# Hand-synchronised cross-attention kernel with image-prompt branch: full five-engine pipeline, one-time setup, software-pipelined batches

A Trainium2 kernel in raw Bass, reviewed for correctness before it was run.

## The reference

~~~python
import numpy as np
import jax
import jax.numpy as jnp
def _softmax(x, axis=-1):
    return jax.nn.softmax(x, axis=axis)
def _gelu(x):
    return jax.nn.gelu(x, approximate=True)
def _silu(x):
    return jax.nn.silu(x)
def _sigmoid(x):
    return jax.nn.sigmoid(x)
def _layernorm(x, axis=-1, eps=1e-05):
    m = jnp.mean(x, axis=axis, keepdims=True)
    v = jnp.var(x, axis=axis, keepdims=True)
    return (x - m) / jnp.sqrt(v + eps)
def _scatter_add(tgt, idx, src, axis=0):
    return tgt.at[idx].add(src)
def _segment_sum(src, seg, n):
    return jax.ops.segment_sum(src, seg, n)
kernel_name = 'mk_xattn_seq_d1_seqx_r4_669047'
def setup_inputs(seed: int=0):
    np.random.seed(seed)
    _w = jnp.asarray
    def _rec_inputs():
        import jax
        import jax.numpy as jnp
        _rk = jax.random.key(seed)
        x = -0.000719 + 1.001 * jax.random.normal(jax.random.fold_in(_rk, 1), (32, 256, 320), jnp.float32)
        _lenS = 256 - jax.random.randint(jax.random.fold_in(_rk, 7), (32,), 0, max(1, 256 // 4) + 1, jnp.int32)
        _lenS2 = 120 - jax.random.randint(jax.random.fold_in(_rk, 8), (32,), 0, max(1, 120 // 4) + 1, jnp.int32)
        _ctx_2048P = jax.random.normal(jax.random.fold_in(_rk, 11), (32, 16, 512), jnp.float32)
        _ctx_2048c = jax.random.dirichlet(jax.random.fold_in(_rk, 511), 0.3 * jnp.ones((16,), jnp.float32), (32, 120))
        _ctx_2048t = jnp.einsum('bsk,bkd->bsd', _ctx_2048c, _ctx_2048P)
        _ctx_2048t = _ctx_2048t * jax.lax.rsqrt(jnp.mean(jnp.square(_ctx_2048t)) + 1e-12) * 0.953939
        ctx_2048 = 0.00257118 + 0.99863 * (_ctx_2048t + 0.3 * jax.random.normal(jax.random.fold_in(_rk, 611), (32, 120, 512), jnp.float32))
        fside_S_0 = jax.random.uniform(jax.random.fold_in(_rk, 12), (256,), jnp.float32, 0.0, 0.999706)
        return (x, ctx_2048, fside_S_0)
    x, ctx_2048, fside_S_0 = _rec_inputs()
    def _L0_xattn_setup():
        import jax, jax.numpy as jnp
        import numpy as np
        HEADS = 20
        NUM_TOKENS = 4
        IP_SCALE = 1.0
        SEM_SCALE = 0.5
        RESCALE = 1.0
        EPS = 1e-12
        def _l2norm(x, axis=-1):
            n = jnp.sqrt(jnp.sum(x * x, axis=axis, keepdims=True))
            return x / jnp.maximum(n, EPS)
        key = jax.random.key(seed)
        ks = jax.random.split(key, 10)
        B, S, C = (2, 256, 320)
        T, E = (81, 512)
        inp = {'hidden_states': jax.random.normal(ks[0], (B, S, C), jnp.float32), 'encoder_hidden_states': jax.random.normal(ks[1], (B, T, E), jnp.float32), 'spatial_mask': jax.random.uniform(ks[2], (S,), jnp.float32), 'W_q': jax.random.normal(ks[3], (C, C), jnp.float32) * C ** (-0.5), 'W_k': jax.random.normal(ks[4], (E, C), jnp.float32) * E ** (-0.5), 'W_v': jax.random.normal(ks[5], (E, C), jnp.float32) * E ** (-0.5), 'W_k_ip': jax.random.normal(ks[6], (E, C), jnp.float32) * E ** (-0.5), 'W_v_ip': jax.random.normal(ks[7], (E, C), jnp.float32) * E ** (-0.5), 'W_out': jax.random.normal(ks[8], (C, C), jnp.float32) * C ** (-0.5), 'b_out': jnp.zeros((C,), jnp.float32)}
        return inp
    _L0_xattn_all = _L0_xattn_setup()
    _L0_xattn_in = {k: v for k, v in _L0_xattn_all.items() if k in ('W_q', 'W_k', 'W_v', 'W_k_ip', 'W_v_ip', 'W_out', 'b_out')}
    del _L0_xattn_all
    return {'x': x, 'ctx_2048': ctx_2048, 'fside_S_0': fside_S_0, 'L0_xattn_W_q': _L0_xattn_in['W_q'], 'L0_xattn_W_k': _L0_xattn_in['W_k'], 'L0_xattn_W_v': _L0_xattn_in['W_v'], 'L0_xattn_W_k_ip': _L0_xattn_in['W_k_ip'], 'L0_xattn_W_v_ip': _L0_xattn_in['W_v_ip'], 'L0_xattn_W_out': _L0_xattn_in['W_out'], 'L0_xattn_b_out': _L0_xattn_in['b_out']}
def reference(x, ctx_2048, fside_S_0, L0_xattn_W_q, L0_xattn_W_k, L0_xattn_W_v, L0_xattn_W_k_ip, L0_xattn_W_v_ip, L0_xattn_W_out, L0_xattn_b_out):
    import jax
    import jax.numpy as jnp
    def _L0_xattn_ref(hidden_states, encoder_hidden_states, spatial_mask, W_q, W_k, W_v, W_k_ip, W_v_ip, W_out, b_out):
        import jax, jax.numpy as jnp
        import numpy as np
        HEADS = 20
        NUM_TOKENS = 4
        IP_SCALE = 1.0
        SEM_SCALE = 0.5
        RESCALE = 1.0
        EPS = 1e-12
        def _l2norm(x, axis=-1):
            n = jnp.sqrt(jnp.sum(x * x, axis=axis, keepdims=True))
            return x / jnp.maximum(n, EPS)
        B, S, C = hidden_states.shape
        H = HEADS
        Dh = C // H
        attn_scale = Dh ** (-0.5)
        residual = hidden_states
        text_ehs = encoder_hidden_states[:, :-NUM_TOKENS]
        ip_ehs = encoder_hidden_states[:, -NUM_TOKENS:]
        def heads(x):
            return x.reshape(B, -1, H, Dh).transpose(0, 2, 1, 3)
        q = heads(hidden_states @ W_q)
        k_t = heads(text_ehs @ W_k)
        v_t = heads(text_ehs @ W_v)
        scores_t = jnp.einsum('bhsd,bhtd->bhst', q, k_t) * attn_scale
        probs_t = jax.nn.softmax(scores_t, axis=-1)
        text_out = jnp.einsum('bhst,bhtd->bhsd', probs_t, v_t)
        text_out = text_out.transpose(0, 2, 1, 3).reshape(B, S, C)
        k_ip = heads(ip_ehs @ W_k_ip)
        v_ip = heads(ip_ehs @ W_v_ip)
        attn_scores = jnp.einsum('bhsd,bhnd->bhsn', q, k_ip) * attn_scale
        qsem = jnp.einsum('bhst,bte->bhse', probs_t, text_ehs)
        qsem = _l2norm(qsem)
        ip_n = _l2norm(ip_ehs)
        sem = jnp.einsum('bhse,bne->bhsn', qsem, ip_n)
        sem = jax.lax.stop_gradient(sem)
        fused = attn_scores + SEM_SCALE * sem
        probs_ip = jax.nn.softmax(fused, axis=-1)
        probs_ip = probs_ip * spatial_mask[None, None, :, None]
        ip_out = jnp.einsum('bhsn,bhnd->bhsd', probs_ip, v_ip)
        ip_out = ip_out.transpose(0, 2, 1, 3).reshape(B, S, C)
        out = text_out + IP_SCALE * ip_out
        out = out @ W_out + b_out
        out = out + residual
        return out / RESCALE
    x = _L0_xattn_ref(x, ctx_2048, fside_S_0, L0_xattn_W_q, L0_xattn_W_k, L0_xattn_W_v, L0_xattn_W_k_ip, L0_xattn_W_v_ip, L0_xattn_W_out, L0_xattn_b_out)
    return x
_drawn_inputs = setup_inputs
def setup_inputs(seed=0):
    import zlib
    import numpy as np
    out = dict(_drawn_inputs(seed))
    spreads = {'L0_xattn_b_out': (0.0, 0.1)}
    factors = {}
    for name, (base, spread) in spreads.items():
        noise = np.random.default_rng([zlib.crc32(name.encode()), seed]).standard_normal(out[name].shape)
        drawn = base * np.exp(spread * noise) if base else spread * noise
        out[name] = jnp.asarray(drawn.astype(out[name].dtype))
    for name, factor in factors.items():
        out[name] = (out[name] * factor).astype(out[name].dtype)
    return out
~~~

## The kernel

A first version; none has passed the check yet.

The kernel computes text attention, the image-prompt (IP) attention with its semantic cosine term, and the output projection with bias and residual, for 32 batches. It works in units of four heads by 128 queries. It gets the squared norm of the averaged context from the Gram matrix of the context, so one product per head yields the row sum, the value output, the IP cosines and the norm terms. Setup loads weights, projects all IP keys and values once and inverts the IP norms. Explicit semaphores then overlap the front, unit and back stages of neighbouring batches on all engines.

~~~python
import concourse.bass as bass
from concourse import mybir
from contextlib import ExitStack
B, S, C = 32, 256, 320
T_ALL, E = 120, 512
N_IP = 4
T = T_ALL - N_IP
H = 20
DH = C // H
SCALE = DH ** -0.5
SEM_SCALE = 0.5
EPS = 1e-12
P = 128
QB = S // P
KC, KE = 3, E // P
ROWS = [P, P, C - 2 * P]
HU = 4
UNITS = H // HU * QB
ALL = B * UNITS
ZW = N_IP + 2 + DH
BLK = ZW + T + ZW
YW = ZW + T
TH = T // 4
FRONT = 5
BACK = 5
def cross_attention(nc, x, xt01, xt2, ctxt, ipt, mask, wq, wk, wv, wki, wvi, wo, bo,
                    ident_c, headmask_c, ipmask_c, out):
    f32 = mybir.dt.float32
    ALU = mybir.AluOpType
    ACT = mybir.ActivationFunctionType
    AX = mybir.AxisListType.X
    ctx = ExitStack()
    with ctx:
        def sb(name, shape, dt=f32):
            return ctx.enter_context(nc.sbuf_tensor(name, shape, dt))
        def ps(name, shape):
            return ctx.enter_context(nc.psum_tensor(name, shape, f32))
        def sem(name):
            return ctx.enter_context(nc.semaphore(name))
        Wq, Wo = sb("Wq", [P, KC, C]), sb("Wo", [P, KC, C])
        Wk, Wv = sb("Wk", [P, KE, C]), sb("Wv", [P, KE, C])
        Wki, Wvi = sb("Wki", [P, KE, C]), sb("Wvi", [P, KE, C])
        ident, ones = sb("ident", [P, P]), sb("ones", [P, P])
        headmask = sb("headmask", [P, P // DH])
        ipmask = sb("ipmask", [H * N_IP, C])
        smask = sb("smask", [P, QB])
        expo = sb("expo", [P, 1])
        ipT, ipT2 = sb("ipT", [P, KE, B * N_IP]), sb("ipT2", [P, KE, B * N_IP])
        ipinv = sb("ipinv", [P, B * N_IP])
        kipT = sb("kipT", [P, KC, B * N_IP])
        vip = sb("vip", [B * N_IP, C])
        xT = [sb(f"xT{i}", [P, KC, S]) for i in range(2)]
        cT = [sb(f"cT{i}", [P, KE, T_ALL]) for i in range(2)]
        xn = [sb(f"xn{i}", [P, QB, C]) for i in range(2)]
        viprep = [sb(f"viprep{i}", [H * N_IP, C]) for i in range(2)]
        qT = [sb(f"qT{i}", [P, KC, S]) for i in range(2)]
        kT = [sb(f"kT{i}", [P, KC, T_ALL]) for i in range(2)]
        kbd = [sb(f"kbd{i}", [P, H, T_ALL]) for i in range(2)]
        rhs = [sb(f"rhs{i}", [T, H // 2, BLK]) for i in range(2)]
        vbd = [sb(f"vbd{i}", [H * N_IP, C]) for i in range(2)]
        rowmax = sb("rowmax", [P, 2, HU])
        shifted = sb("shifted", [P, 2, HU, T_ALL])
        prob = sb("prob", [P, 4, HU, T])
        probT = sb("probT", [T, 2, HU, P])
        yp = sb("yp", [P, 2, HU, T])
        half1 = sb("half1", [P, HU, T // 2])
        yq = [sb(f"yq{i}", [P, QB * H, TH]) for i in range(2)]
        zlo = [sb(f"zlo{i}", [P, QB * H, ZW]) for i in range(2)]
        sip = [sb(f"sip{i}", [P, QB * H, N_IP]) for i in range(2)]
        norm2, floor2, norm2c, rnorm, rl = (sb(n, [P, QB * H]) for n in
                                            ("norm2", "floor2", "norm2c", "rnorm", "rl"))
        cosn = sb("cosn", [P, QB * H, N_IP])
        fused = sb("fused", [P, QB * H, N_IP])
        fmax, fsum, frec, fscale = (sb(n, [P, QB * H]) for n in ("fmax", "fsum", "frec", "fscale"))
        fsh = sb("fsh", [P, QB * H, N_IP])
        fexp = sb("fexp", [P, QB * H, N_IP])
        pip = [sb(f"pip{i}", [P, QB, H * N_IP]) for i in range(2)]
        on = [sb(f"on{i}", [P, QB, C]) for i in range(2)]
        pipT = sb("pipT", [H * N_IP, S])
        oT = sb("oT", [P, KC, S])
        y = [sb(f"y{i}", [P, QB, C]) for i in range(2)]
        scoresP = [ps(f"scoresP{i}", [P, 512]) for i in range(2)]
        transP = ps("transP", [P, 512])
        sharedP = ps("sharedP", [P, 512])
        yP = [ps(f"yP{i}", [P, 2, 512]) for i in range(2)]
        vip_dram = nc.dram_tensor("vip_scratch", (B, N_IP, C), f32, kind="Internal").ap()
        weights_in, consts_in, vip_out = sem("weights_in"), sem("consts_in"), sem("vip_out")
        batch_in = [sem(f"batch_in{i}") for i in range(2)]
        xn_in = [sem(f"xn_in{i}") for i in range(2)]
        vip_in = [sem(f"vip_in{i}") for i in range(2)]
        stored = [sem(f"stored{i}") for i in range(2)]
        preset, ip_squared = sem("preset"), sem("ip_squared")
        ip_norm_mm, ip_k_mm, ip_v_mm = sem("ip_norm_mm"), sem("ip_k_mm"), sem("ip_v_mm")
        ip_floor, ip_inv, kip_ready, vip_ready = (sem("ip_floor"), sem("ip_inv"), sem("kip_ready"),
                                                  sem("vip_ready"))
        scores_mm, max_done, shift_done, exp_done = (sem("scores_mm"), sem("max_done"),
                                                     sem("shift_done"), sem("exp_done"))
        trans_mm, probT_ready, y_mm, yp_done, zlo_done = (sem("trans_mm"), sem("probT_ready"),
                                                          sem("y_mm"), sem("yp_done"), sem("zlo_done"))
        sip_done, half1_done, yq_done = sem("sip_done"), sem("half1_done"), sem("yq_done")
        front_mm, front_free = sem("front_mm"), sem("front_free")
        back_mm, back_free = sem("back_mm"), sem("back_free")
        g_copied, kip_copied, kbd_ready, vbd_ready = (sem("g_copied"), sem("kip_copied"),
                                                      sem("kbd_ready"), sem("vbd_ready"))
        norm2_done, floor_done, rl_done, norm2c_done, rnorm_done, on_done = (
            sem("norm2_done"), sem("floor_done"), sem("rl_done"), sem("norm2c_done"),
            sem("rnorm_done"), sem("on_done"))
        cos_done, fused_done, fmax_done, fsh_done, fexp_done = (
            sem("cos_done"), sem("fused_done"), sem("fmax_done"), sem("fsh_done"), sem("fexp_done"))
        fsum_done, frec_done, fscale_done, pip_done = (sem("fsum_done"), sem("frec_done"),
                                                       sem("fscale_done"), sem("pip_done"))
        block = ctx.enter_context(nc.Block())
        N_WEIGHTS = 16 * 12
        N_CONSTS = 16 * 4
        IP_STEPS = 2
        def wait(eng, s, n):
            if not isinstance(n, int) or n > 0:
                eng.wait_ge(s, n)
        def is_unit(b, u):
            return not isinstance(b, int) or 0 <= UNITS * b + u < ALL
        def is_batch(b):
            return not isinstance(b, int) or 0 <= b < B
        def every_batch(eng, batch):
            for b in (-1, 0, 1):
                batch(b, b % 2, b // 2)
            with eng.Fori(1, B // 2 - 1) as i:
                for par in range(2):
                    batch(i * 2 + par, par, i)
            for b in (B - 2, B - 1, B, B + 1):
                batch(b, b % 2, b // 2)
        def slot(u):
            u %= UNITS
            return slice(u % QB * H + u // QB * HU, u % QB * H + u // QB * HU + HU)
        @block.sync
        def _(sp):
            sp.dma_start(ipT[:], ipt).then_inc(weights_in, 16)
            sp.dma_start(Wki[:], wki.rearrange("(k p) n -> p k n", p=P)).then_inc(weights_in, 16)
            sp.dma_start(Wvi[:], wvi.rearrange("(k p) n -> p k n", p=P)).then_inc(weights_in, 16)
            for w, src in ((Wq, wq), (Wo, wo)):
                sp.dma_start(w[:, 0:2, :], src[0:2 * P, :].rearrange("(k p) n -> p k n", p=P)).then_inc(
                    weights_in, 16)
                sp.dma_start(w[0:ROWS[2], 2, :], src[2 * P:C, :]).then_inc(weights_in, 16)
            sp.dma_start(Wo[ROWS[2]:ROWS[2] + 1, 2, :], bo).then_inc(weights_in, 16)
            sp.dma_start(Wk[:], wk.rearrange("(k p) n -> p k n", p=P)).then_inc(weights_in, 16)
            sp.dma_start(Wv[:], wv.rearrange("(k p) n -> p k n", p=P)).then_inc(weights_in, 16)
            def load_batch(b, par):
                sp.dma_start(xT[par][:, 0:2, :], xt01[b]).then_inc(batch_in[par], 16)
                sp.dma_start(xT[par][0:ROWS[2], 2, :], xt2[b]).then_inc(batch_in[par], 16)
                sp.dma_start(cT[par][:], ctxt[b]).then_inc(batch_in[par], 16)
            load_batch(0, 0)
            sp.wait_ge(vip_ready, 1)
            sp.dma_start(vip_dram.rearrange("b n c -> (b n) c"), vip[:]).then_inc(vip_out, 16)
            sp.wait_ge(vip_out, 16)
            def batch(b, par, pair):
                if is_batch(b + 2):
                    wait(sp, front_mm, FRONT * (b + 1))
                    load_batch(b + 2, par)
                if is_batch(b):
                    wait(sp, vbd_ready, b - 1)
                    sp.dma_start(viprep[par][:], vip_dram[b].unsqueeze(0).broadcast_to(
                        [H, N_IP, C])).then_inc(vip_in[par], 16)
                    wait(sp, back_free, BACK * (b - 1))
                    sp.dma_start(xn[par][:], x[b].rearrange("(q p) c -> p q c", p=P)).then_inc(
                        xn_in[par], 16)
                if is_batch(b - 2):
                    wait(sp, back_free, BACK * (b - 1))
                    sp.dma_start(out[b - 2].rearrange("(q p) c -> p q c", p=P), y[par][:]).then_inc(
                        stored[par], 16)
            every_batch(sp, batch)
            for par in range(2):
                sp.wait_ge(stored[par], 16 * (B // 2))
        @block.tensor
        def _(pe):
            mm, tr = nc.tensor.matmul, nc.tensor.transpose
            pe.wait_ge(preset, 1)
            pe.wait_ge(ip_squared, 1)
            for k in range(KE):
                last = mm(transP[:, 0:B * N_IP], ones[:], ipT2[:, k, :], start=k == 0, stop=k == KE - 1)
            last.then_inc(ip_norm_mm, 1)
            pe.wait_ge(weights_in, N_WEIGHTS)
            for m in range(KC):
                for k in range(KE):
                    last = mm(sharedP[0:ROWS[m], m * P:(m + 1) * P], Wki[:, k, m * P:m * P + ROWS[m]],
                              ipT[:, k, :], start=k == 0, stop=k == KE - 1)
            last.then_inc(ip_k_mm, 1)
            for k in range(KE):
                last = mm(scoresP[0][:, 0:C], ipT[:, k, :], Wvi[:, k, :], start=k == 0, stop=k == KE - 1)
            last.then_inc(ip_v_mm, 1)
            pe.wait_ge(consts_in, N_CONSTS)
            pe.wait_ge(kip_ready, 1)
            pe.wait_ge(vip_ready, 1)
            pe.wait_ge(ip_floor, 1)
            def front(b, par, pair, piece):
                if not is_batch(b):
                    return
                if piece == 0:
                    pe.wait_ge(batch_in[par], 48 * (pair + 1))
                    wait(pe, back_free, BACK * (b - 3) + 3)
                wait(pe, front_free, FRONT * b + piece)
                if piece == 0:
                    for m in range(2):
                        for k in range(KC):
                            last = mm(sharedP[:, m * S:(m + 1) * S], Wq[0:ROWS[k], k, m * P:(m + 1) * P],
                                      xT[par][0:ROWS[k], k, :], start=k == 0, stop=k == KC - 1)
                elif piece == 1:
                    for k in range(KC):
                        last = mm(sharedP[0:ROWS[2], 0:S], Wq[0:ROWS[k], k, 2 * P:C],
                                  xT[par][0:ROWS[k], k, :], start=k == 0, stop=k == KC - 1)
                elif piece == 2:
                    for m in range(KC):
                        for k in range(KE):
                            last = mm(sharedP[0:ROWS[m], m * T:(m + 1) * T],
                                      Wk[:, k, m * P:m * P + ROWS[m]], cT[par][:, k, 0:T],
                                      start=k == 0, stop=k == KE - 1)
                elif piece == 3:
                    for k in range(KE):
                        last = mm(sharedP[0:T, 0:C], cT[par][:, k, 0:T], Wv[:, k, :],
                                  start=k == 0, stop=k == KE - 1)
                else:
                    for k in range(KE):
                        last = mm(sharedP[0:T, 0:T_ALL], cT[par][:, k, 0:T], cT[par][:, k, :],
                                  start=k == 0, stop=k == KE - 1)
                last.then_inc(front_mm, 1)
            def back(b, par, pair, piece):
                if not is_batch(b):
                    return
                if piece in (0, 3) and (not isinstance(b, int) or b + 3 < B):
                    wait(pe, front_free, FRONT * (b + 3 if piece else b + 3))if False else None
                if piece == 0:
                    wait(pe, front_free, FRONT * (b + 2) if not isinstance(b, int) else FRONT * min(b + 2, B))
                    wait(pe, pip_done, b + 1)
                if piece == 3:
                    wait(pe, front_free, FRONT * (b + 4) if not isinstance(b, int) else FRONT * min(b + 4, B))
                wait(pe, back_free, BACK * b + piece)
                if piece == 0:
                    for q in range(QB):
                        last = tr(sharedP[0:H * N_IP, q * P:(q + 1) * P], pip[par][:, q, :], ident[:])
                elif piece in (1, 2):
                    if piece == 1:
                        pe.wait_ge(on_done, b + 1)
                        pe.wait_ge(vbd_ready, b + 1)
                    tiles = (0, 1) if piece == 1 else (2,)
                    for m in tiles:
                        for q in range(QB):
                            at = m % 2 * S + q * P
                            mm(sharedP[0:ROWS[m], at:at + P], on[par][:, q, m * P:m * P + ROWS[m]],
                               ident[:], start=m == tiles[0] and q == 0, stop=False, is_transpose=True,
                               skip_group_check=True)
                    for m in tiles:
                        last = mm(sharedP[0:ROWS[m], m % 2 * S:m % 2 * S + S],
                                  vbd[par][:, m * P:m * P + ROWS[m]], pipT[:], start=False, stop=True,
                                  skip_group_check=True)
                else:
                    q = piece - 3
                    for m in range(KC):
                        rows = ROWS[m] + (m == KC - 1)
                        last = mm(sharedP[:, 0:C], oT[0:rows, m, q * P:(q + 1) * P], Wo[0:rows, m, :],
                                  start=m == 0, stop=m == KC - 1)
                last.then_inc(back_mm, 1)
            def scores(b, par, u):
                if not is_unit(b, u):
                    return
                g, q = u // QB, u % QB
                m = g // 2
                if u == 0:
                    pe.wait_ge(kbd_ready, b + 1)
                    pe.wait_ge(front_free, FRONT * b + 2)
                wait(pe, shift_done, UNITS * b + u - 1)
                mm(scoresP[u % 2][:, 0:HU * T_ALL], qT[par][0:ROWS[m], m, q * P:(q + 1) * P],
                   kbd[par][0:ROWS[m], g * HU:(g + 1) * HU, :], start=True, stop=True).then_inc(scores_mm, 1)
            def transposes(b, par, u):
                if not is_unit(b, u):
                    return
                pe.wait_ge(exp_done, UNITS * b + u + 1)
                wait(pe, probT_ready, UNITS * b + u)
                for h in range(HU):
                    last = tr(transP[0:T, h * P:(h + 1) * P], prob[:, (2 * par + u) % 4, h, :], ident[:])
                last.then_inc(trans_mm, 1)
            def products(b, par, u):
                if not is_unit(b, u):
                    return
                if u == 0:
                    pe.wait_ge(front_free, FRONT * (b + 1))
                pe.wait_ge(probT_ready, UNITS * b + u + 1)
                wait(pe, yp_done, UNITS * b + u - 1)
                wait(pe, zlo_done, UNITS * b + u - 1)
                for h in range(HU):
                    r = h % 2
                    last = mm(yP[u % 2][:, h // 2, r * YW:(r + 1) * YW], probT[:, u % 2, h, :],
                              rhs[par][:, u // QB * 2 + h // 2, r * ZW:r * ZW + YW], start=True, stop=True)
                last.then_inc(y_mm, 1)
            SLOTS = {(0, 0): (back, -2, 0), (0, 1): (back, -2, 1), (1, 0): (back, -2, 2),
                     (1, 1): (front, 1, 0), (2, 0): (front, 1, 1), (2, 1): (front, 1, 2),
                     (3, 0): (front, 1, 3), (3, 1): (front, 1, 4),
                     (4, 1): (back, -2, 3), (5, 1): (back, -2, 4)}
            def batch(b, par, pair):
                def shared(u, k):
                    if (u, k) in SLOTS:
                        what, off, piece = SLOTS[u, k]
                        what(b + off, (par + off) % 2, pair + (par + off) // 2, piece)
                for u in range(UNITS):
                    shared(u, 0)
                    if u + 2 < UNITS:
                        scores(b, par, u + 2)
                    else:
                        scores(b + 1, 1 - par, u + 2 - UNITS)
                    transposes(b, par, u)
                    shared(u, 1)
                    if u:
                        products(b, par, u - 1)
                    else:
                        products(b - 1, 1 - par, UNITS - 1)
            every_batch(pe, batch)
        @block.scalar
        def _(act):
            copy = nc.scalar.copy
            act.dma_start(ident[:], ident_c).then_inc(consts_in, 16)
            act.dma_start(headmask[:], headmask_c).then_inc(consts_in, 16)
            act.dma_start(ipmask[:], ipmask_c).then_inc(consts_in, 16)
            act.dma_start(smask[:], mask).then_inc(consts_in, 16)
            act.wait_ge(ip_k_mm, 1)
            act.wait_ge(preset, 1)
            copy(kipT[:, 0:2, :], sharedP[:, 0:2 * P].rearrange("p (m n) -> p m n", m=2))
            copy(kipT[0:ROWS[2], 2, :], sharedP[0:ROWS[2], 2 * P:3 * P]).then_inc(kip_ready, 1)
            act.wait_ge(ip_v_mm, 1)
            copy(vip[:], scoresP[0][:, 0:C]).then_inc(vip_ready, 1)
            def front(b, par, pair, piece):
                if not is_batch(b):
                    return
                act.wait_ge(front_mm, FRONT * b + piece + 1)
                if piece == 0:
                    wait(act, scores_mm, UNITS * (b - 1))
                    copy(qT[par][:, 0:2, :], sharedP[:, 0:2 * S].rearrange("p (m s) -> p m s", m=2)
                         ).then_inc(front_free, 1)
                elif piece == 1:
                    copy(qT[par][0:ROWS[2], 2, :], sharedP[0:ROWS[2], 0:S]).then_inc(front_free, 1)
                elif piece == 2:
                    wait(act, kbd_ready, b - 1)
                    copy(kT[par][:, 0:2, 0:T], sharedP[:, 0:2 * T].rearrange("p (m t) -> p m t", m=2))
                    copy(kT[par][0:ROWS[2], 2, 0:T], sharedP[0:ROWS[2], 2 * T:3 * T]).then_inc(front_free, 1)
                elif piece == 3:
                    wait(act, y_mm, UNITS * (b - 1))
                    for r in range(2):
                        at = r * YW + ZW - DH
                        last = copy(rhs[par][:, :, at:at + DH],
                                    sharedP[0:T, 0:C].rearrange("p (j r d) -> p r j d", r=2, d=DH)[:, r])
                    last.then_inc(front_free, 1)
                else:
                    copy(rhs[par][:, :, ZW:YW], sharedP[0:T, 0:T].unsqueeze(1).broadcast_to(
                        [T, H // 2, T])).then_inc(g_copied, 1)
            def back(b, par, pair, piece):
                if not is_batch(b):
                    return
                act.wait_ge(back_mm, BACK * b + piece + 1)
                if piece == 0:
                    copy(pipT[:], sharedP[0:H * N_IP, 0:S]).then_inc(back_free, 1)
                elif piece == 1:
                    copy(oT[:, 0:2, :], sharedP[:, 0:2 * S].rearrange("p (m s) -> p m s", m=2)
                         ).then_inc(back_free, 1)
                else:
                    copy(oT[0:ROWS[2], 2, :], sharedP[0:ROWS[2], 0:S]).then_inc(back_free, 1)
            def evac_trans(b, par, u):
                if not is_unit(b, u):
                    return
                act.wait_ge(trans_mm, UNITS * b + u + 1)
                wait(act, y_mm, UNITS * b + u - 1)
                copy(probT[:, u % 2, :, :], transP[0:T, :].rearrange("t (h s) -> t h s", h=HU)
                     ).then_inc(probT_ready, 1)
            def exp_unit(b, par, u):
                if not is_unit(b, u):
                    return
                act.wait_ge(shift_done, UNITS * b + u + 1)
                wait(act, yp_done, UNITS * b + u - 3)
                nc.scalar.activation(prob[:, (2 * par + u) % 4, :, :], shifted[:, u % 2, :, 0:T], ACT.Exp,
                                     scale=SCALE).then_inc(exp_done, 1)
            def evac_zlo(b, par, u):
                if not is_unit(b, u):
                    return
                act.wait_ge(yp_done, UNITS * b + u + 1)
                if u == 0:
                    wait(act, cos_done, b - 1)
                    wait(act, on_done, b - 1)
                z = yP[u % 2][:, :, 0:2 * YW]
                for r in range(2):
                    at = r * (YW + T)
                    dst = zlo[par][:, slot(u), :].rearrange("p (k r) z -> p r k z", r=2)[:, r]
                    last = copy(dst, z[:, :, at:at + ZW])
                last.then_inc(zlo_done, 1)
            SLOTS = {(0, 0): (back, -2, 0), (0, 1): (back, -2, 1), (1, 0): (back, -2, 2),
                     (1, 1): (front, 1, 0), (2, 0): (front, 1, 1), (2, 1): (front, 1, 2),
                     (3, 0): (front, 1, 3), (3, 1): (front, 1, 4)}
            def batch(b, par, pair):
                def shared(u, k):
                    if (u, k) in SLOTS:
                        what, off, piece = SLOTS[u, k]
                        what(b + off, (par + off) % 2, pair + (par + off) // 2, piece)
                for u in range(UNITS):
                    shared(u, 0)
                    evac_trans(b, par, u)
                    shared(u, 1)
                    if u + 1 < UNITS:
                        exp_unit(b, par, u + 1)
                    else:
                        exp_unit(b + 1, 1 - par, 0)
                    if u >= 2:
                        evac_zlo(b, par, u - 2)
                    else:
                        evac_zlo(b - 1, 1 - par, u - 2 + UNITS)
                    if u == 8 and is_batch(b - 1):
                        act.wait_ge(fsh_done, b)
                        wait(act, pip_done, b - 1)
                        nc.scalar.activation(fexp[:], fsh[:], ACT.Exp).then_inc(fexp_done, 1)
            every_batch(act, batch)
        @block.vector
        def _(dve):
            v = nc.vector
            v.memset(ones[:], 1.0)
            v.memset(kipT[:], 0.0)
            for i in range(2):
                v.memset(kT[i][:], 0.0)
                v.memset(rhs[i][:], 0.0)
            v.memset(oT[:], 1.0).then_inc(preset, 1)
            dve.wait_ge(preset, 1)
            for i in range(2):
                for r in range(2):
                    at = r * (YW + 0) + N_IP
                    v.memset(rhs[i][:, :, at:at + 1], 1.0)
            dve.wait_ge(weights_in, N_WEIGHTS)
            v.tensor_tensor(ipT2[:], ipT[:], ipT[:], ALU.mult).then_inc(ip_squared, 1)
            dve.wait_ge(ip_norm_mm, 1)
            v.tensor_scalar(ipinv[:], transP[:, 0:B * N_IP], EPS * EPS, 1.0 / SEM_SCALE ** 2,
                            ALU.max, ALU.mult).then_inc(ip_floor, 1)
            dve.wait_ge(consts_in, N_CONSTS)
            def softmax_shift(b, par, u):
                if not is_unit(b, u):
                    return
                sc = scoresP[u % 2][:, 0:HU * T_ALL].rearrange("p (h t) -> p h t", h=HU)
                dve.wait_ge(scores_mm, UNITS * b + u + 1)
                v.tensor_reduce(rowmax[:, u % 2, :], sc[:, :, 0:T], AX, ALU.max).then_inc(max_done, 1)
                dve.wait_ge(max_done, UNITS * b + u + 1)
                wait(dve, exp_done, UNITS * b + u - 1)
                wait(dve, sip_done, UNITS * b + u - 1)
                v.tensor_tensor(shifted[:, u % 2, :, :], sc, rowmax[:, u % 2, :].unsqueeze(2).broadcast_to(
                    [P, HU, T_ALL]), ALU.subtract).then_inc(shift_done, 1)
            def y_times_p(b, par, u):
                if not is_unit(b, u):
                    return
                dve.wait_ge(y_mm, UNITS * b + u + 1)
                wait(dve, half1_done, UNITS * b + u - 1)
                yv = yP[u % 2][:, :, ZW:ZW + 2 * T].rearrange("p k (r t) -> p k r t", r=2)
                v.tensor_tensor(yp[:, u % 2, :, :].rearrange("p (k r) t -> p k r t", r=2), yv,
                                prob[:, (2 * par + u) % 4, :, :].rearrange("p (k r) t -> p k r t", r=2),
                                ALU.mult).then_inc(yp_done, 1)
            def z_columns(b, par):
                if not is_batch(b):
                    return
                dve.wait_ge(g_copied, b + 1)
                if isinstance(b, int) and b == 0:
                    dve.wait_ge(ip_inv, 1)
                for r in range(2):
                    at = r * YW
                    last = v.tensor_tensor(
                        rhs[par][:, :, at:at + N_IP],
                        sharedP[0:T, T:T_ALL].unsqueeze(1).broadcast_to([T, H // 2, N_IP]),
                        ipinv[0:T, bass.ds(b * N_IP, N_IP)].unsqueeze(1).broadcast_to([T, H // 2, N_IP]),
                        ALU.mult)
                last.then_inc(front_free, 1)
            def norms(b, par):
                if not is_batch(b):
                    return
                dve.wait_ge(yq_done, UNITS * (b + 1))
                dve.wait_ge(zlo_done, UNITS * (b + 1))
                z = zlo[par]
                v.tensor_reduce(norm2[:], yq[par][:], AX, ALU.add).then_inc(norm2_done, 1)
                v.scalar_tensor_tensor(floor2[:], z[:, :, N_IP], EPS * EPS, z[:, :, N_IP], ALU.mult,
                                       ALU.mult).then_inc(floor_done, 1)
                v.reciprocal(rl[:], z[:, :, N_IP]).then_inc(rl_done, 1)
                dve.wait_ge(norm2_done, b + 1)
                dve.wait_ge(floor_done, b + 1)
                wait(dve, rnorm_done, b)
                v.tensor_tensor(norm2c[:], norm2[:], floor2[:], ALU.max).then_inc(norm2c_done, 1)
                dve.wait_ge(rl_done, b + 1)
                wait(dve, back_mm, BACK * (b - 1))
                v.tensor_tensor(on[par][:].rearrange("p q (h d) -> p (q h) d", d=DH), z[:, :, ZW - DH:ZW],
                                rl[:].unsqueeze(2).broadcast_to([P, QB * H, DH]), ALU.mult).then_inc(on_done, 1)
            def per_head(t):
                return t[:].unsqueeze(2).broadcast_to([P, QB * H, N_IP])
            def ip_scores(b, par):
                if not is_batch(b):
                    return
                dve.wait_ge(rnorm_done, b + 1)
                v.tensor_tensor(cosn[:], zlo[par][:, :, 0:N_IP], per_head(rnorm), ALU.mult).then_inc(cos_done, 1)
                dve.wait_ge(cos_done, b + 1)
                dve.wait_ge(sip_done, UNITS * (b + 1))
                v.scalar_tensor_tensor(fused[:], sip[par][:], SCALE, cosn[:], ALU.mult,
                                       ALU.add).then_inc(fused_done, 1)
                dve.wait_ge(fused_done, b + 1)
                v.tensor_reduce(fmax[:], fused[:], AX, ALU.max).then_inc(fmax_done, 1)
                dve.wait_ge(fmax_done, b + 1)
                wait(dve, fexp_done, b)
                v.tensor_tensor(fsh[:], fused[:], per_head(fmax), ALU.subtract).then_inc(fsh_done, 1)
            def ip_probs(b, par):
                if not is_batch(b):
                    return
                dve.wait_ge(fexp_done, b + 1)
                v.tensor_reduce(fsum[:], fexp[:], AX, ALU.add).then_inc(fsum_done, 1)
                dve.wait_ge(fsum_done, b + 1)
                v.reciprocal(frec[:], fsum[:]).then_inc(frec_done, 1)
                dve.wait_ge(frec_done, b + 1)
                v.tensor_tensor(fscale[:].rearrange("p (q h) -> p q h", q=QB),
                                frec[:].rearrange("p (q h) -> p q h", q=QB),
                                smask[:].unsqueeze(2).broadcast_to([P, QB, H]), ALU.mult).then_inc(fscale_done, 1)
                dve.wait_ge(fscale_done, b + 1)
                wait(dve, back_mm, BACK * (b - 1))
                v.tensor_tensor(pip[par][:].rearrange("p q (h n) -> p (q h) n", n=N_IP), fexp[:],
                                per_head(fscale), ALU.mult).then_inc(pip_done, 1)
            def output(b, par, pair, q):
                if not is_batch(b):
                    return
                dve.wait_ge(back_mm, BACK * b + 4 + q)
                if q == 0:
                    dve.wait_ge(xn_in[par], 16 * (pair + 1))
                    wait(dve, stored[par], 16 * pair)
                v.tensor_tensor(y[par][:, q, :], sharedP[:, 0:C], xn[par][:, q, :], ALU.add).then_inc(back_free, 1)
            def batch(b, par, pair):
                for u in range(UNITS):
                    if u in (5, 6):
                        output(b - 2, par, pair - 1, u - 5)
                    if u >= 2:
                        y_times_p(b, par, u - 2)
                    else:
                        y_times_p(b - 1, 1 - par, u - 2 + UNITS)
                    if u + 1 < UNITS:
                        softmax_shift(b, par, u + 1)
                    else:
                        softmax_shift(b + 1, 1 - par, 0)
                    if u == 3:
                        z_columns(b + 1, 1 - par)
                        norms(b - 1, 1 - par)
                    if u == 8:
                        ip_scores(b - 1, 1 - par)
                    if u == 9:
                        ip_probs(b - 1, 1 - par)
            every_batch(dve, batch)
        @block.gpsimd
        def _(pool):
            g = nc.gpsimd
            g.memset(expo[:], -0.5).then_inc(preset, 1)
            pool.wait_ge(preset, 2)
            pool.wait_ge(ip_floor, 1)
            g.tensor_tensor(ipinv[:], ipinv[:], expo[:].broadcast_to([P, B * N_IP]), ALU.pow).then_inc(ip_inv, 1)
            pool.wait_ge(consts_in, N_CONSTS)
            pool.wait_ge(kip_ready, 1)
            def ip_columns(b, par, u):
                if not is_unit(b, u):
                    return
                pool.wait_ge(shift_done, UNITS * b + u + 1)
                if u == 0:
                    wait(pool, fused_done, b - 1)
                g.tensor_copy(sip[par][:, slot(u), :], shifted[:, u % 2, :, T:T_ALL]).then_inc(sip_done, 1)
            def halve(b, par, u):
                if not is_unit(b, u):
                    return
                pool.wait_ge(yp_done, UNITS * b + u + 1)
                wait(pool, yq_done, UNITS * b + u)
                g.tensor_tensor(half1[:], yp[:, u % 2, :, 0:T // 2], yp[:, u % 2, :, T // 2:T],
                                ALU.add).then_inc(half1_done, 1)
                pool.wait_ge(half1_done, UNITS * b + u + 1)
                if u == 0:
                    wait(pool, norm2_done, b - 1)
                g.tensor_tensor(yq[par][:, slot(u), :], half1[:, :, 0:TH], half1[:, :, TH:2 * TH],
                                ALU.add).then_inc(yq_done, 1)
            def k_blocks(b, par, m):
                if not is_batch(b):
                    return
                rows, heads = ROWS[m], ROWS[m] // DH
                if m == 0:
                    pool.wait_ge(front_free, FRONT * b + 3)
                    g.tensor_copy(kT[par][:, :, T:T_ALL], kipT[:, :, bass.ds(b * N_IP, N_IP)]).then_inc(
                        kip_copied, 1)
                    pool.wait_ge(kip_copied, b + 1)
                    wait(pool, scores_mm, UNITS * (b - 1))
                last = g.tensor_tensor(
                    kbd[par][0:rows, m * (P // DH):m * (P // DH) + heads, :],
                    kT[par][0:rows, m, :].unsqueeze(1).broadcast_to([rows, heads, T_ALL]),
                    headmask[0:rows, 0:heads].unsqueeze(2).broadcast_to([rows, heads, T_ALL]), ALU.mult)
                if m == KC - 1:
                    last.then_inc(kbd_ready, 1)
            def vip_blocks(b, par, pair):
                if not is_batch(b):
                    return
                pool.wait_ge(vip_in[par], 16 * (pair + 1))
                wait(pool, back_mm, BACK * (b - 1) - 2)
                g.tensor_tensor(vbd[par][:], viprep[par][:], ipmask[:], ALU.mult).then_inc(vbd_ready, 1)
            def batch(b, par, pair):
                for u in range(UNITS):
                    if u + 1 < UNITS:
                        ip_columns(b, par, u + 1)
                    else:
                        ip_columns(b + 1, 1 - par, 0)
                    if u >= 2:
                        halve(b, par, u - 2)
                    else:
                        halve(b - 1, 1 - par, u - 2 + UNITS)
                    if u in (3, 4):
                        for m in ((0,), (1, 2))[u - 3]:
                            k_blocks(b + 1, 1 - par, m)
                    if u == 5 and is_batch(b - 1):
                        pool.wait_ge(norm2c_done, b)
                        wait(pool, cos_done, b - 1)
                        g.tensor_tensor(rnorm[:], norm2c[:], expo[:].broadcast_to([P, QB * H]),
                                        ALU.pow).then_inc(rnorm_done, 1)
                    if u == 8:
                        vip_blocks(b - 1, 1 - par, pair - 1 + par)
            every_batch(pool, batch)
def kernel(**inputs):
    import numpy as np
    import concourse.bacc as bacc
    from concourse.bass_utils import run_bass_kernel_spmd
    f = {k: np.asarray(a) for k, a in inputs.items()}
    x, c = f["x"], f["ctx_2048"]
    xt = x.transpose(0, 2, 1)
    ct = c.transpose(0, 2, 1).reshape(B, KE, P, T_ALL)
    ip = c[:, T:, :].reshape(B * N_IP, KE, P)
    heads_of_rows = np.arange(P) // DH
    arrays = {
        "x": x,
        "xt01": xt[:, :2 * P].reshape(B, 2, P, S).transpose(0, 2, 1, 3),
        "xt2": xt[:, 2 * P:],
        "ctxt": ct.transpose(0, 2, 1, 3),
        "ipt": ip.transpose(2, 1, 0),
        "mask": f["fside_S_0"].reshape(QB, P).T,
        "wq": f["L0_xattn_W_q"], "wk": f["L0_xattn_W_k"], "wv": f["L0_xattn_W_v"],
        "wki": f["L0_xattn_W_k_ip"], "wvi": f["L0_xattn_W_v_ip"], "wo": f["L0_xattn_W_out"],
        "bo": f["L0_xattn_b_out"].reshape(1, C),
        "ident": np.eye(P, dtype=np.float32),
        "headmask": (heads_of_rows[:, None] == np.arange(P // DH)[None]).astype(np.float32),
        "ipmask": (np.arange(H * N_IP)[:, None] // N_IP == np.arange(C)[None] // DH).astype(np.float32),
    }
    nc = bacc.Bacc("TRN2", target_bir_lowering=False, num_devices=1)
    ins, args = {}, []
    for name, a in arrays.items():
        a = np.ascontiguousarray(a)
        ins[f"in_{name}"] = a
        args.append(nc.dram_tensor(f"in_{name}", a.shape, mybir.dt.from_np(a.dtype), kind="ExternalInput").ap())
    args.append(nc.dram_tensor("out_y", (B, S, C), mybir.dt.float32, kind="ExternalOutput").ap())
    cross_attention(nc, *args)
    r = run_bass_kernel_spmd(nc, [ins], core_ids=[0])
    return r.results[0]["out_y"]
~~~

## The check

The check is the build for the chip, then a run in the instruction-level simulator with its race detector on. The run must end, and the outputs must be finite and agree with the reference within bounds. The ways it can end:

A. it passes
B. a data race: two accesses to the same memory (SBUF, PSUM or DRAM) that nothing orders, a PSUM bank conflict among them
C. a semaphore race: a wait that different increments can meet, or an increment or clear that is not ordered with a wait and can change what the wait sees
D. deadlock or hang: instructions wait on each other for ever, whether the build finds the cycle, the simulator stops, or the run times out
E. NaN or inf turns up in an output or on the way
F. wrong values: finite, but they differ from the reference by more than the check allows
G. a read of memory that was never written or still holds another tile's data, or an access out of bounds
H. the build refuses the kernel: no space, an operand or instruction that the hardware rules do not allow, or a check of the builder such as low-precision accumulation
I. the chip stops the program with an error

## The review, before the run

**Setup semaphores, the highest risk.**

`weights_in` is incremented only in the sync block, by 16 per DMA:
- `ipT`, `Wki` and `Wvi` make 3.
- The loop over `(Wq, wq), (Wo, wo)` issues two each, which brings the count to 7.
- The bias row `Wo[ROWS[2]:ROWS[2] + 1, 2, :]` makes 8.
- `Wk` and `Wv` make 10.

The most it can reach is 160. The constant is `N_WEIGHTS = 16 * 12`, which is 192. Both `dve.wait_ge(weights_in, N_WEIGHTS)` and `pe.wait_ge(weights_in, N_WEIGHTS)` ask for 192. The `load_batch` DMAs increment `batch_in`, and the ACT loads increment `consts_in`, so nothing supplies the missing 32.

The consequences engine by engine:
- VectorE stops before `ip_squared`.
- TensorE stops at `pe.wait_ge(ip_squared, 1)`.
- ScalarE stops at `ip_k_mm`.
- GpSimd stops at `ip_floor`.
- SP issues `load_batch(0, 0)` and stops at `vip_ready`.

No engine can free another, so no batch starts. This place deserves the least trust.

`consts_in` is right: four DMAs against `16 * 4`.

**`preset`.** VectorE increments it after the `oT` memset, and GpSimd increments it after the tiny `expo` memset. Nothing orders the two. PE, ACT and VectorE wait for 1, which for PE and VectorE either increment can meet.

GpSimd's will normally come first. Then `dve.wait_ge(preset, 1)` does not prove that `v.memset(rhs[i][:], 0.0)` finished before the ones columns are written. This is a real semaphore ambiguity, and it happens earlier in time than the stall. A strict detector that stops at once could report it first.

**Other shared semaphores.** `front_free` (ACT four times, VectorE once) and `back_free` (ACT three times, VectorE twice) also have two writers. Each increment is chained through `front_mm`, `back_mm` or `g_copied`, so their order is fixed.

**PSUM.** 2 + 1 + 1 + 4 banks make exactly 8.
- `sharedP` is handed over by `front_free` and `back_free`.
- `transP` is handed over by `probT_ready`.
- `yP` is rewritten only after `yp_done` and `zlo_done`. The ACT read of `yP` waits for `yp_done`, so it does not meet the VectorE read.
- In back pieces 1 and 2 only the first fp32 transpose has start set. Later transposes land on cleared bits in other columns, and the `vbd` product then accumulates. This agrees with the Trainium skill's "PSUM — Partial Sum Buffer", where start clears the written-bits of the whole bank in the touched quadrants and not the data.

**SBUF.** The buffers sum to about 153 KiB per partition, which fits.

**Layouts.** `BLK` = 160 and `YW` = 138.
- Even heads read columns 0–137 and odd heads read 22–159.
- The z part of an odd head lands at 254–275 of `yP`, which matches `r * (YW + T)`.
- The y columns are 22–253, which matches `ZW:ZW + 2 * T`.
- The ones columns at 4 and 142 match `z[:, :, N_IP]`.

**Loop bounds.** `Fori(1, 15)` covers batches 2–29, and the Python calls cover −1 to 1 and 30 to 33. `b + 2` reaches 31 at most inside the loop.

**Numerics.** Row maxima are subtracted before both exponentials. `ipinv` is (4·|ip|²)^-0.5 = 0.5/|ip|, which carries `SEM_SCALE`. `rnorm` is floored by EPS² times the squared row sum.

**Uninitialised reads.** Rows 64–127 of `kT` and `kipT` chunk 2 are preset to zero. Row 64 of `oT` is preset to 1 for the bias.

**Build doubts.** The `viprep` load pairs an [80, 320] destination with a [20, 4, 320] broadcast source. `pow` is also used in a GpSimd `tensor_tensor`. Either might be refused, but nothing shown says so.

The choice is between the early ambiguity on `preset` and the unreachable count of 192. The stall holds under any timing and any detector policy.

Chances: A 1%, B 5%, C 29%, D 49%, E 1%, F 1%, G 2%, H 11%, I 1%.

Forecast: D.

## The result

The version failed with a semaphore race.

~~~text
SemaphoreRace: DVE (I-2461) increments semaphore 111:preset from 1 to 2 and is not ordered after PE (I-199)'s wait for it >= 1, which can be met by Pool (I-3358) (incremented it to 1) and also by this update: on hardware the wait may pass after either.
~~~

## The repair

A later version passed the same check. Against the failing version:

~~~diff
--- before.py
+++ after.py
@@ -45,6 +45,7 @@
         ipmask = sb("ipmask", [H * N_IP, C])
         smask = sb("smask", [P, QB])
         expo = sb("expo", [P, 1])
+        scale_c = sb("scale_c", [P, 1])
         ipT, ipT2 = sb("ipT", [P, KE, B * N_IP]), sb("ipT2", [P, KE, B * N_IP])
         ipinv = sb("ipinv", [P, B * N_IP])
         kipT = sb("kipT", [P, KC, B * N_IP])
@@ -54,7 +55,7 @@
         xn = [sb(f"xn{i}", [P, QB, C]) for i in range(2)]
         viprep = [sb(f"viprep{i}", [H * N_IP, C]) for i in range(2)]
         qT = [sb(f"qT{i}", [P, KC, S]) for i in range(2)]
-        kT = [sb(f"kT{i}", [P, KC, T_ALL]) for i in range(2)]
+        kT = [sb(f"kT{i}", [P, KC, T]) for i in range(2)]
         kbd = [sb(f"kbd{i}", [P, H, T_ALL]) for i in range(2)]
         rhs = [sb(f"rhs{i}", [T, H // 2, BLK]) for i in range(2)]
         vbd = [sb(f"vbd{i}", [H * N_IP, C]) for i in range(2)]
@@ -89,7 +90,7 @@
         xn_in = [sem(f"xn_in{i}") for i in range(2)]
         vip_in = [sem(f"vip_in{i}") for i in range(2)]
         stored = [sem(f"stored{i}") for i in range(2)]
-        preset, ip_squared = sem("preset"), sem("ip_squared")
+        preset, expo_set, ip_squared = sem("preset"), sem("expo_set"), sem("ip_squared")
         ip_norm_mm, ip_k_mm, ip_v_mm = sem("ip_norm_mm"), sem("ip_k_mm"), sem("ip_v_mm")
         ip_floor, ip_inv, kip_ready, vip_ready = (sem("ip_floor"), sem("ip_inv"), sem("kip_ready"),
                                                   sem("vip_ready"))
@@ -100,8 +101,7 @@
         sip_done, half1_done, yq_done = sem("sip_done"), sem("half1_done"), sem("yq_done")
         front_mm, front_free = sem("front_mm"), sem("front_free")
         back_mm, back_free = sem("back_mm"), sem("back_free")
-        g_copied, kip_copied, kbd_ready, vbd_ready = (sem("g_copied"), sem("kip_copied"),
-                                                      sem("kbd_ready"), sem("vbd_ready"))
+        g_copied, kbd_ready, vbd_ready = sem("g_copied"), sem("kbd_ready"), sem("vbd_ready")
         norm2_done, floor_done, rl_done, norm2c_done, rnorm_done, on_done = (
             sem("norm2_done"), sem("floor_done"), sem("rl_done"), sem("norm2c_done"),
             sem("rnorm_done"), sem("on_done"))
@@ -110,7 +110,7 @@
         fsum_done, frec_done, fscale_done, pip_done = (sem("fsum_done"), sem("frec_done"),
                                                        sem("fscale_done"), sem("pip_done"))
         block = ctx.enter_context(nc.Block())
-        N_WEIGHTS = 16 * 12
+        N_WEIGHTS = 16 * 10
         N_CONSTS = 16 * 4
         IP_STEPS = 2
         def wait(eng, s, n):
@@ -224,13 +224,11 @@
             def back(b, par, pair, piece):
                 if not is_batch(b):
                     return
-                if piece in (0, 3) and (not isinstance(b, int) or b + 3 < B):
-                    wait(pe, front_free, FRONT * (b + 3 if piece else b + 3))if False else None
+                if piece in (0, 3):
+                    n = b + 3 if piece == 0 else b + 4
+                    pe.wait_ge(front_free, FRONT * (min(n, B) if isinstance(n, int) else n))
                 if piece == 0:
-                    wait(pe, front_free, FRONT * (b + 2) if not isinstance(b, int) else FRONT * min(b + 2, B))
-                    wait(pe, pip_done, b + 1)
-                if piece == 3:
-                    wait(pe, front_free, FRONT * (b + 4) if not isinstance(b, int) else FRONT * min(b + 4, B))
+                    pe.wait_ge(pip_done, b + 1)
                 wait(pe, back_free, BACK * b + piece)
                 if piece == 0:
                     for q in range(QB):
@@ -241,15 +239,14 @@
                         pe.wait_ge(vbd_ready, b + 1)
                     tiles = (0, 1) if piece == 1 else (2,)
                     for m in tiles:
+                        mm(sharedP[0:ROWS[m], m % 2 * S:m % 2 * S + S], vbd[par][:, m * P:m * P + ROWS[m]],
+                           pipT[:], start=m == tiles[0], stop=False, skip_group_check=True)
+                    for m in tiles:
                         for q in range(QB):
                             at = m % 2 * S + q * P
-                            mm(sharedP[0:ROWS[m], at:at + P], on[par][:, q, m * P:m * P + ROWS[m]],
-                               ident[:], start=m == tiles[0] and q == 0, stop=False, is_transpose=True,
-                               skip_group_check=True)
-                    for m in tiles:
-                        last = mm(sharedP[0:ROWS[m], m % 2 * S:m % 2 * S + S],
-                                  vbd[par][:, m * P:m * P + ROWS[m]], pipT[:], start=False, stop=True,
-                                  skip_group_check=True)
+                            last = mm(sharedP[0:ROWS[m], at:at + P], on[par][:, q, m * P:m * P + ROWS[m]],
+                                      ident[:], start=False, stop=True, is_transpose=True,
+                                      skip_group_check=True)
                 else:
                     q = piece - 3
                     for m in range(KC):
@@ -336,8 +333,8 @@
                     copy(qT[par][0:ROWS[2], 2, :], sharedP[0:ROWS[2], 0:S]).then_inc(front_free, 1)
                 elif piece == 2:
                     wait(act, kbd_ready, b - 1)
-                    copy(kT[par][:, 0:2, 0:T], sharedP[:, 0:2 * T].rearrange("p (m t) -> p m t", m=2))
-                    copy(kT[par][0:ROWS[2], 2, 0:T], sharedP[0:ROWS[2], 2 * T:3 * T]).then_inc(front_free, 1)
+                    copy(kT[par][:, 0:2, :], sharedP[:, 0:2 * T].rearrange("p (m t) -> p m t", m=2))
+                    copy(kT[par][0:ROWS[2], 2, :], sharedP[0:ROWS[2], 2 * T:3 * T]).then_inc(front_free, 1)
                 elif piece == 3:
                     wait(act, y_mm, UNITS * (b - 1))
                     for r in range(2):
@@ -415,9 +412,7 @@
         def _(dve):
             v = nc.vector
             v.memset(ones[:], 1.0)
-            v.memset(kipT[:], 0.0)
             for i in range(2):
-                v.memset(kT[i][:], 0.0)
                 v.memset(rhs[i][:], 0.0)
             v.memset(oT[:], 1.0).then_inc(preset, 1)
             dve.wait_ge(preset, 1)
@@ -492,8 +487,7 @@
                 v.tensor_tensor(cosn[:], zlo[par][:, :, 0:N_IP], per_head(rnorm), ALU.mult).then_inc(cos_done, 1)
                 dve.wait_ge(cos_done, b + 1)
                 dve.wait_ge(sip_done, UNITS * (b + 1))
-                v.scalar_tensor_tensor(fused[:], sip[par][:], SCALE, cosn[:], ALU.mult,
-                                       ALU.add).then_inc(fused_done, 1)
+                v.tensor_tensor(fused[:], sip[par][:], cosn[:], ALU.add).then_inc(fused_done, 1)
                 dve.wait_ge(fused_done, b + 1)
                 v.tensor_reduce(fmax[:], fused[:], AX, ALU.max).then_inc(fmax_done, 1)
                 dve.wait_ge(fmax_done, b + 1)
@@ -545,8 +539,9 @@
         @block.gpsimd
         def _(pool):
             g = nc.gpsimd
-            g.memset(expo[:], -0.5).then_inc(preset, 1)
-            pool.wait_ge(preset, 2)
+            g.memset(scale_c[:], SCALE)
+            g.memset(expo[:], -0.5).then_inc(expo_set, 1)
+            pool.wait_ge(expo_set, 1)
             pool.wait_ge(ip_floor, 1)
             g.tensor_tensor(ipinv[:], ipinv[:], expo[:].broadcast_to([P, B * N_IP]), ALU.pow).then_inc(ip_inv, 1)
             pool.wait_ge(consts_in, N_CONSTS)
@@ -557,7 +552,8 @@
                 pool.wait_ge(shift_done, UNITS * b + u + 1)
                 if u == 0:
                     wait(pool, fused_done, b - 1)
-                g.tensor_copy(sip[par][:, slot(u), :], shifted[:, u % 2, :, T:T_ALL]).then_inc(sip_done, 1)
+                g.tensor_tensor(sip[par][:, slot(u), :], shifted[:, u % 2, :, T:T_ALL],
+                                scale_c[:].unsqueeze(2).broadcast_to([P, HU, N_IP]), ALU.mult).then_inc(sip_done, 1)
             def halve(b, par, u):
                 if not is_unit(b, u):
                     return
@@ -576,21 +572,22 @@
                 rows, heads = ROWS[m], ROWS[m] // DH
                 if m == 0:
                     pool.wait_ge(front_free, FRONT * b + 3)
-                    g.tensor_copy(kT[par][:, :, T:T_ALL], kipT[:, :, bass.ds(b * N_IP, N_IP)]).then_inc(
-                        kip_copied, 1)
-                    pool.wait_ge(kip_copied, b + 1)
                     wait(pool, scores_mm, UNITS * (b - 1))
-                last = g.tensor_tensor(
-                    kbd[par][0:rows, m * (P // DH):m * (P // DH) + heads, :],
-                    kT[par][0:rows, m, :].unsqueeze(1).broadcast_to([rows, heads, T_ALL]),
-                    headmask[0:rows, 0:heads].unsqueeze(2).broadcast_to([rows, heads, T_ALL]), ALU.mult)
+                to = kbd[par][0:rows, m * (P // DH):m * (P // DH) + heads, :]
+                def spread(cols, k):
+                    w = cols.stop - cols.start
+                    return g.tensor_tensor(
+                        to[:, :, cols], k.unsqueeze(1).broadcast_to([rows, heads, w]),
+                        headmask[0:rows, 0:heads].unsqueeze(2).broadcast_to([rows, heads, w]), ALU.mult)
+                spread(slice(0, T), kT[par][0:rows, m, :])
+                last = spread(slice(T, T_ALL), kipT[0:rows, m, bass.ds(b * N_IP, N_IP)])
                 if m == KC - 1:
                     last.then_inc(kbd_ready, 1)
             def vip_blocks(b, par, pair):
                 if not is_batch(b):
                     return
                 pool.wait_ge(vip_in[par], 16 * (pair + 1))
-                wait(pool, back_mm, BACK * (b - 1) - 2)
+                wait(pool, back_mm, BACK * (b - 1))
                 g.tensor_tensor(vbd[par][:], viprep[par][:], ipmask[:], ALU.mult).then_inc(vbd_ready, 1)
             def batch(b, par, pair):
                 for u in range(UNITS):
~~~

## Which parts matter

Each of these was run through the same check:

- only the part of the repair at lines 48 to 57 (from `ipT, ipT2 = sb("ipT", [P, KE, B * N_IP]), sb("ipT2", [P, KE, B * N_IP]`) of the failing version: was refused by the build ("IndexError: slice (Some(116), Some(120), None) for dimension 2 is out of range [0, 116] for [128, 3, 116] /   line 616, in _: every_batch(pool, batch) /   line 126, in every_batch: batch(b, b % 2, b // 2)")
- only the part of the repair at lines 113 to 252 (from `N_WEIGHTS = 16 * 12`) of the failing version: failed with a semaphore race, as before
- only the part of the repair at lines 339 to 420 (from `copy(kT[par][:, 0:2, 0:T], sharedP[:, 0:2 * T].rearrange("p (m t) -> p`) of the failing version: was refused by the build ("AssertionError: tensor_copy free size mismatch: AP[0] has 240 elements per partition, AP[1] has 232 elements per partition /   line 125, in every_batch: batch(b, b % 2, b // 2) /   line 400, in batch: shared(u, 1)")
- the repair without its part at lines 113 to 252 (from `N_WEIGHTS = 16 * 12`) of the failing version: deadlocked ("DeadlockException: Deadlock detected! / simulate(): machine quiescent with 43 timeline(s) still parked — deadlock: /   core 0 I-1646: parked on SemWait { wait: SyncWait { sync_type: semaphore, id: 115, ant_name: Some("ip_k_mm"), wait_mode: sem_ge_imm, wait_value: Some(1), wait_reg: None }, receive_overhead_ns: 4 }")
- the repair without its part at lines 339 to 420 (from `copy(kT[par][:, 0:2, 0:T], sharedP[:, 0:2 * T].rearrange("p (m t) -> p`) of the failing version: passed the check
- the repair without its part at lines 495 to 549 (from `v.scalar_tensor_tensor(fused[:], sip[par][:], SCALE, cosn[:], ALU.mult`) of the failing version: failed with a semaphore race, as before

## Why

**The fault.** Two engines raise one semaphore, and three engines wait for only the first of its two increments.

The increments are `v.memset(oT[:], 1.0).then_inc(preset, 1)` on VectorE and `g.memset(expo[:], -0.5).then_inc(preset, 1)` on GpSimd. Nothing orders one against the other. The waits are `pe.wait_ge(preset, 1)`, `act.wait_ge(preset, 1)` and `dve.wait_ge(preset, 1)`. Only `pool.wait_ge(preset, 2)` asks for both.

**How the message comes about.**
- GpSimd's memset of a [P, 1] tile is its first instruction and has no wait before it. It takes `preset` from 0 to 1.
- PE's only wait on `preset`, which stands first in its block, is then met. This is the message's PE (I-199).
- VectorE must first fill `ones`, `kipT`, both `kT`, both `rhs` and `oT`. Its increment, DVE (I-2461), comes later and takes the count from 1 to 2.
- No chain makes PE's wait precede that increment. The value 1 could come from Pool or from VectorE, so the wait does not say which memset has finished.

All this happens in setup, before any batch.

**What removes it.** The Pool lines now read `g.memset(expo[:], -0.5).then_inc(expo_set, 1)` and `pool.wait_ge(expo_set, 1)`, with `expo_set` declared beside `preset`. Each of these two semaphores now has one producer, so `preset` ≥ 1 can only mean VectorE's increment. This cures the ambiguity; it does not merely hide it.

The run of the repair without its part at lines 495 to 549 failed with a semaphore race, as before, so that part is necessary. The part also holds the `scalar_tensor_tensor` change and the `scale_c` memset. No run splits it, but only the two Pool lines touch `preset`.

**A second fault behind the first.** SP issues ten DMAs on `weights_in`, which give 160, while `N_WEIGHTS = 16 * 12` asks for 192.

The run of the repair without its part at lines 113 to 252 deadlocked, with a waiter parked on `ip_k_mm`. Only ScalarE waits there, as its first wait. PE would raise `ip_k_mm` only after `pe.wait_ge(ip_squared, 1)`. VectorE raises `ip_squared` only after its own wait for 192. SP has issued its ten loads by then and stops later, at `vip_ready`.

The printed message names `ip_k_mm`, not `weights_in`; the arithmetic supplies that link. The same part alone left the semaphore race, so the count is not the cause of the reported failure.

**Unrelated lines.** The part at lines 339 to 420 is not needed, since the repair passed without it. Applied alone, it and the part at lines 48 to 57 were refused by the build. The smaller `kT` needs the changed `k_blocks`, since the old one still names columns 116 to 120. The full-width copies of the part at lines 339 to 420 need the smaller `kT`: 240 elements against 232. Neither refusal says anything about the race.

**Not settled.** The part at lines 113 to 252 also changes the `front_free` count for back piece 0 and the order of transposes and `vbd` products. No run tests these apart from `N_WEIGHTS`. Moving `SCALE` into `sip` and the stricter `back_mm` wait in `vip_blocks` are likewise not isolated. Whether `expo_set` and `16 * 10` alone would pass was not run.

## On a chip

By the code the ambiguous wait itself would probably do little harm: PE next waits for `ip_squared`, and ScalarE has waited for `ip_k_mm` just before, both raised only after VectorE has issued all its memsets. VectorE's own early pass is covered only by its in-order queue and the `oT` memset in between. The failing version would nevertheless hang on a chip through the count of 192 against 160; both points rest on the code, and no chip run is shown.

## The review in hindsight

The review named the cause but chose another letter. Its `preset` paragraph gives both producers, the three waits for 1 and the likely order with GpSimd first. The tool's message agrees on the producers and the order, and names PE's wait.

The step that went wrong is "The stall holds under any timing and any detector policy." That is true of the stall, but the question was which failure comes first. The review had already written that the ambiguity "happens earlier in time than the stall" and that a strict detector "could report it first". It then weighed certainty instead of order.

The check runs with the race detector on, and the race is complete at VectorE's increment. That stands before `dve.wait_ge(weights_in, N_WEIGHTS)` in the same block. A stall shows only once every engine has stopped. Program order in the VectorE block therefore favoured the race before any run.

The count of 160 against 192 was right: with the race cured and that part left out, the kernel deadlocked.

## What to carry to other kernels

When two engines increment one semaphore, a wait for less than the total can be ambiguous unless the increments are ordered with it or with one another. For each wait on such a semaphore, check which increments can meet it; the repair here gave each producer its own semaphore. Count issued DMAs against the constant waited for whenever a load list is written or changed. When a kernel holds two certain faults, place both in program order: in this check the race was reported at the increment, while the deadlock showed when the simulated machine had gone quiet.
